# A change to a kernel

A Trainium2 kernel in raw Bass. Each change is traced through the code before it is run; then its result is given, and at the end why.

## The inputs

From the reference program:

~~~python
kernel_name = 'mk_perceiver_d1_seqx_r2_40a6de'
~~~

The reference program's inputs, by name, type and shape:

~~~text
x: float32 [4, 128, 512]
ctx_1024: float32 [4, 2048, 512]
L0_xattn_Wq: float32 [512, 512]
L0_xattn_bq: float32 [512]
L0_xattn_Wk: float32 [512, 512]
L0_xattn_bk: float32 [512]
L0_xattn_Wv: float32 [512, 512]
L0_xattn_bv: float32 [512]
L0_xattn_Wo: float32 [512, 512]
L0_xattn_bo: float32 [512]
L0_attn_Wq: float32 [512, 512]
L0_attn_Wk: float32 [512, 512]
L0_attn_Wv: float32 [512, 512]
L0_attn_Eq: float32 [129, 32]
L0_attn_Ek: float32 [129, 32]
L0_attn_Ev: float32 [129, 32]
L0_ffn_Wq: float32 [512, 512]
L0_ffn_bq: float32 [512]
L0_ffn_Wk: float32 [512, 512]
L0_ffn_bk: float32 [512]
L0_ffn_Wv: float32 [512, 512]
L0_ffn_bv: float32 [512]
L0_ffn_Wp: float32 [512, 512]
L0_ffn_bp: float32 [512]
L0_ffn_Wr: float32 [15, 512]
L0_ffn_br: float32 [15]
L0_ffn_Ws: float32 [2, 512]
L0_ffn_bs: float32 [2]
L0_ffn_temperature: float32 [16, 1, 1]
L0_ffn_query_embedding: float32 [16, 1, 32]
~~~

## The kernel

This version passes the check below. Parts that the changes do not touch are left out, as marked.

~~~python
from contextlib import ExitStack
import concourse.bass as bass
import numpy as np
from concourse import mybir
F32 = mybir.dt.float32
F32R = mybir.dt.float32r
ACT = mybir.ActivationFunctionType
ALU = mybir.AluOpType
AX = mybir.AxisListType
P = 128
B = 4
D = 512
C = D // P
H = 16
HD = D // H
J = P // HD
# ... lines 17 to 19 left out
NR = 15
NG = NR + 2
# ... lines 22 to 24 left out
WIN = P + LB - 1
ROWS = J * WIN
RUN = ROWS - LB + 1
PITCH = ROWS + LB + 4
# ... lines 29 to 32 left out
def program(nc, a, out):
    with ExitStack() as ctx:
# ... lines 35 to 38 left out
        x_res = sb("x_res", [P, B, D])
# ... lines 40 to 58 left out
        k_t = sb("k_t", [P, C, D])
        v_buf = sb("v_buf", [P, 2, B, D])
        extra = sb("extra", [P, 4096])
# ... lines 62 to 65 left out
        bias3 = extra[:, 0:3 * D].rearrange("p (n e) -> p n e", n=3)
        ident = sb("ident", [P, P])
# ... lines 68 to 80 left out
        w_gate = sb("w_gate", [P, C, NG])
        b_gate = sb("b_gate", [P, NG])
        gate = sb("gate", [P, B, NG])
# ... lines 84 to 86 left out
        ps = ctx.enter_context(nc.psum_tensor("ps", [P, 8, 512], F32))
# ... lines 88 to 109 left out
            return 6 if t == 0 and i % 2 else 4
        def v_bank(t, b):
            if (t, b) == (0, 0) or (t == T - 1 and b in (1, 3)):
# ... lines 113 to 118 stand in the diff
                return 6 + w
            return 4 if t + 2 < T else w
        def piece(t, p, n=1):
# ... lines 122 to 134 stand in the diff
        ring = blocks[:, :].rearrange("p g j q -> p (g j q)")
        flat = s_buf[:, :, :, :].rearrange("p n h q -> p (n h q)")
        def staged(n):
            base = n % SLOTS * 2 * ROWS
            return ring[:, base:base + 2 * ROWS].rearrange("p (g j w) -> p g j w", g=2, j=J)
        def rows_of(t):
            return t.rearrange("p (b r) -> p b r", b=B)
        def rk_part(u):
            return rows_of(flat[:, u * B * ROWS:(u + 1) * B * ROWS])
        def rq_part(u):
            slot = u % 3
            if slot == 2:
                return rows_of(extra[:, 0:B * ROWS])
            return rows_of(flat[:, (C + slot) * B * ROWS:(C + slot + 1) * B * ROWS])
        def heads(t):
            return t.rearrange("p b (j w) -> p b j w", j=J)[:, :, :, 0:P]
        lg_all = flat[:, 0:G * ROWS].rearrange("p (u b j w) -> p u b j w", u=C, b=B, j=J)[:, :, :, :, 0:P]
        def lg(u):
            return flat[:, u * B * ROWS:(u + 1) * B * ROWS].rearrange("p (n w) -> p n w", w=WIN)[:, :, 0:P]
        ev_rows = v_buf[:, 1]
        def per_head(t, b):
            return t[:, :].rearrange("p (c b j o) -> p b c j o", c=C, b=B, o=1)[:, b].broadcast_to([P, C, J, HD])
        def by_head(t):
            return t.rearrange("p (c j d) -> p c j d", c=C, j=J)
        q3 = s_buf[:, 1, 0:16, :].rearrange("p (b a) n -> p b (a n)", b=B)
# ... lines 160 to 163 left out
        def lg3(u):
            return s_buf[:, 0, u * H:(u + 1) * H, :]
        def probs_t(u):
            return blocks[:, u * B:(u + 1) * B]
        names = """x_in wq_in wk_in wv_in cols_in bv_in bo_in tab_in ctx_in_0 ctx_in_1 ctx_hi ctx_lo wq_split xq_split wkv_hi wkv_lo wraw_in wodd_in wsplit_hi wsplit_lo wo_lo
            tab_mul ones_done pos_psum pos_done x_hi_done x_lo_done small_in
            ident_done stats_done mv_done eps_done std_done rstd_done ln_done tr_done q_psum qadd_done qblk_done xb_done
# ... lines 171 to 177 stand in the diff
            at_psum at_done at_dve av2 av2_evac av2_t av2_mul av2_done ev2 ev_t ev_mul x2_psum x2_done
            soft_a soft_b soft_c soft_d
            b3_in xp_done
            q3_psum q3_bias q3_sq q3_ss q3_rt q3_rn q3_rsp qe_done q3_done q3t_psum q3t_act q3t_dve k3_psum k3_evac v3_psum v3_done
            lg3_psum max3 sub3 exp3 sum3 rinv3 rexp3 rb_psum ot3_done at3_psum at3_done av3 ot3_evac ot3_hi ot3_lo
            g_psum g_bias g_max g_sub g_exp g_top g_steps y_psum fin_done out_done""".split()
        s = {n: sem(n) for n in names}
        block = ctx.enter_context(nc.Block())
        WEIGHTS = [("Wo1", "kv_psum", k_step(T - 1, C - 1) + 1), ("Wk2", "kv_psum", 8 * T), ("Wq2", "wo_psum", B), ("Wv2", "k2_psum", C),
                   ("Wq3", "q2_psum", C), ("Wk3", "v2_psum", B), ("Wv3", "q3_psum", B), ("Wp3", "k3_psum", C)]
        @block.sync
        def _(sp):
# ... lines 190 to 192 left out
            load(x_res[:], x_rows, "x_in")
# ... lines 194 to 220 left out
            def rel_store(n):
                kind = n // 2 % 2
                sp.wait_ge(s["rk_evac" if kind else "rq_evac"], n // 4 * 2 + n % 2 + 1)
# ... lines 224 to 226 left out
            def rel_load(kind, u):
# ... lines 228 to 230 left out
                rows = bass.AP(scratch.tensor, first, [[B * PITCH - 1, P], [PITCH, B], [1, RUN]])
# ... lines 232 to 256 left out
            for b in range(B):
                sp.wait_ge(s["fin_done"], b + 1)
                sp.dma_start(out[b], x_res[:, b, :]).then_inc(s["out_done"], 16)
            sp.wait_ge(s["out_done"], 16 * B)
        @block.tensor
        def _(pe):
            mm = nc.tensor.matmul
            PARTS = ((0, 0), (0, 1), (1, 0))
            x_parts, w_parts = (x_hi, x_lo), (w_hi, w_lo)
            def transposes(y, k, b):
                pe.wait_ge(s["ln_done"], B * k + b + 1)
                for c in range(C):
                    last = nc.tensor.transpose(ps[:, ln_bank(k, b), c * P:(c + 1) * P], y[:, b, c * P:(c + 1) * P], ident[:])
                last.then_inc(s["tr_done"], 1)
            def proj_t(slot, bank, done, hg, low_ready=None, x_parts=x_parts):
                for n, (u, v) in enumerate(PARTS):
                    if n == 2 and low_ready is not None:
                        pe.wait_ge(s[low_ready[0]], low_ready[1])
                    for c in range(C):
                        last = mm(ps[:, bank, :], w_parts[v][:, slot, c, hg * P:(hg + 1) * P], x_parts[u][:, c, :],
                                  start=n + c == 0, stop=n == 2 and c == C - 1)
                last.then_inc(done, 1)
            def proj_half(slot, bank, done, hg, k):
                terms = [(u, v, c) for u, v in PARTS for c in range(C)]
                for u, v, c in terms[6 * k:6 * k + 6]:
                    last = mm(ps[:, bank, :], w_parts[v][:, slot, c, hg * P:(hg + 1) * P], x_parts[u][:, c, :],
# ... lines 283 to 290 stand in the diff
                last.then_inc(done, 1)
            def residual_in(b):
                if b == 0:
                    pe.wait_ge(s["xb_done"], 1)
                    pe.wait_ge(s["kv_evac"], 8 * T)
                elif b == 1:
                    pe.wait_ge(s["attn_dve"], T + 2)
                mm(ps[:, OUT_BANKS[b], :], ident[:], x_res[:, b, :], start=True, stop=False, skip_group_check=True)
            def out_proj1(c):
                pe.wait_ge(s["x_hi_done"], C + c + 1)
                pe.wait_ge(s["wo_lo"], c + 1)
                lasts = c == C - 1
                for b in range(B):
                    for u, v in PARTS if lasts else PARTS[:2]:
                        if b == 0 and u:
                            pe.wait_ge(s["x_lo_done"], c + 1)
                        last = mm(ps[:, OUT_BANKS[b], :], ctx_parts[1][u][:, c, b * P:(b + 1) * P], w_parts[v][:, 0, c, :],
# ... lines 308 to 310 left out
                if not lasts:
                    pe.wait_ge(s["x_lo_done"], c + 1)
# ... lines 313 to 315 left out
            def out_proj(slot, bank, done, b, x_parts=x_parts, low_ready=None):
                for n, (u, v) in enumerate(PARTS):
                    if n == 2 and low_ready is not None:
                        pe.wait_ge(s[low_ready], b + 1)
# ... lines 320 to 322 left out
                last.then_inc(done, 1)
            def weight_ready(n):
                pe.wait_ge(s["wsplit_lo"], n)
            def project_k(t, i):
# ... lines 327 to 337 left out
                proj_t(0, k_bank(t, i), s["kv_psum"], i, low_ready=("ctx_lo", C * t + C) if i == 0 else None,
                       x_parts=ctx_parts[t % 2])
# ... lines 340 to 351 left out
            def score(t, w):
# ... lines 353 to 360 left out
                for b in range(B):
                    for j in range(J):
                        rows, keys = slice(j * HD, (j + 1) * HD), slice(b * P, (b + 1) * P)
# ... lines 364 to 366 left out
            def attend(t, w):
# ... lines 368 to 383 left out
                bank = av_bank(t, w)
                opens = w >= 2 and t + 2 < T
                probs = piece(t, 2 * w, 2).rearrange("p e (u i q v) -> p (e u) i q v", u=2, i=2, v=2)
                for b in range(B):
                    for j in range(J):
                        h = w * J + j
                        last = mm(ps[j * HD:(j + 1) * HD, bank, b * P:(b + 1) * P], v_of(t)[:, b, h * HD:(h + 1) * HD],
                                  probs[:, j, b // 2, :, b % 2], start=b == 0 and (opens or t == 0),
                                  stop=opens or t == T - 1, skip_group_check=True)
# ... lines 393 to 401 stand in the diff
                if w_part is wq_lo:
                    pe.wait_ge(s["wq_split"], 3)
                for hg in range(C):
                    for c in range(C):
                        mm(ps[:, hg, :], w_part[:, c, hg * P:(hg + 1) * P], xq_hi[:, c, :],
                           start=w_part is wq_hi and c == 0, stop=False, skip_group_check=True)
            pe.wait_ge(s["xq_split"], B)
            for hg in range(C):
                for c in range(C):
                    last = mm(ps[:, hg, :], wq_hi[:, c, hg * P:(hg + 1) * P], xq_lo[:, c, :],
                              start=False, stop=c == C - 1, skip_group_check=True)
# ... lines 413 to 415 left out
            mm(ps[:, 5, 0:2 * P - 1], r_all[0:HD, :], pos_w[0:HD, 0:2 * P - 1], start=True,
# ... lines 417 to 439 left out
            attend(T - 2, 1)
            project_v(T - 1, 3)
# ... lines 442 to 457 stand in the diff
                if hg == 0 and k == 0:
                    pe.wait_ge(s["x1_done"], 1)
                if hg == 0 and k == 1:
                    pe.wait_ge(s["x_lo_done"], 2 * C)
                if k == 0 and hg > 0:
                    pe.wait_ge(s["kf_evac"], hg)
                proj_half(1, 4, s["k2_psum"], hg, k)
# ... lines 465 to 470 stand in the diff
                proj_half(0, 5, s["q2_psum"], hg, k)
            def relative(n):
                hg, kind, part = n // 4, n // 2 % 2, n % 2
                rows_lb, table = (q_lb, 0) if kind else (k_lb, 1)
                if n == 0:
                    pe.wait_ge(s["x1_done"], B)
                elif n % 4 in (1, 2):
                    pe.wait_ge(s["rq_evac"], 2 * hg + n % 4)
                else:
                    pe.wait_ge(s["rk_evac"], 2 * ((n - 1) // 4) + (1 if n % 4 == 3 else 2))
                if part == 0:
                    pe.wait_ge(s["q2_evac" if kind else "kf_evac"], hg + 1)
                for g in (2 * part, 2 * part + 1):
                    for j in range(J):
                        rows = slice(j * HD, (j + 1) * HD)
                        group = rows_lb[rows, hg, g * LB:(g + 1) * LB, :].rearrange("p l b -> p (l b)")
                        window = P - LB * (g + 1)
                        last = mm(ps[:, j, g % 2 * WIN:(g % 2 + 1) * WIN], group, tab[rows, table, window:window + WIN],
                                  start=True, stop=True, skip_group_check=True)
                last.then_inc(s["rel_psum"], 1)
            def values2(b, bank):
                if b == 0:
                    weight_ready(3)
                if b < 2:
                    pe.wait_ge(s["rk_evac"], 2 * C)
                else:
                    pe.wait_ge(s["at_done"], B + b - 1)
                proj_n(1, bank, s["v2_psum"], b)
            def logits(u):
# ... lines 500 to 506 stand in the diff
                    for b in range(B):
                        mm(ps[:, 4 + j, b * P:(b + 1) * P], heads(rq_part(u))[:, b, j, :], ident[:],
                           start=b == 0, stop=False, is_transpose=True, skip_group_check=True)
# ... lines 510 to 517 stand in the diff
                if u < C - 1:
                    pe.wait_ge(s["exp2"], u + 1)
                if u == 0:
                    pe.wait_ge(s["v2_evac"], 2)
                elif u == 2:
                    pe.wait_ge(s["lg_done"], C)
                for b in range(B):
# ... lines 525 to 529 left out
                    for j in range(J):
                        last = nc.tensor.transpose(ps[:, base + b, j * P:(j + 1) * P], lg_all[:, u, b, j, :], ident[:])
# ... lines 532 to 558 left out
            pe.wait_ge(s["v2_evac"], B)
            for hg in range(C):
# ... lines 561 to 564 left out
                for b in range(B):
                    if hg == C - 1:
                        pe.wait_ge(s["at_done"], 2 * B + b + 1)
                    for j in range(J):
                        part = slice((hg * J + j) * HD, (hg * J + j + 1) * HD)
                        last = mm(ps[j * HD:(j + 1) * HD, b, hg * P:(hg + 1) * P], v_buf[:, 1, b, part],
                                  probs_t(hg)[:, b, j, :], start=hg == 0, stop=hg == C - 1, skip_group_check=True)
                    if hg == C - 1:
                        last.then_inc(s["av2"], 1)
# ... lines 574 to 580 stand in the diff
                if bank == 1:
                    for b in range(B):
                        attended_t(b)
                for n in range(8):
                    for i in range(4):
                        l = i * HD + bank * 8 + n
                        last = mm(ps[i * HD:(i + 1) * HD, 4 + bank, n * 64:(n + 1) * 64], ev_rel[:, l, :],
                                  blocks[:, :, :, l].rearrange("p (u b) j -> p b u j", u=C), start=n == 0, stop=n == 7,
                                  skip_group_check=True)
                last.then_inc(s["ev2"], 1)
# ... lines 591 to 612 stand in the diff
            queries3(1)
            transposes(y_ln, 2, 3)
            queries3(2)
            queries3(3)
            def keys3(hg):
# ... lines 618 to 629 stand in the diff
                    for b in range(B):
                        last = nc.tensor.transpose(ps[:, hg, b * P:(b + 1) * P], q3[:, b, hg * P:(hg + 1) * P], ident[:])
                    last.then_inc(s["q3t_psum"], 1)
            def logits3(u):
# ... lines 634 to 639 left out
                for b in range(B):
                    for j in range(J):
                        rows = slice(j * HD, (j + 1) * HD)
                        cols_b = slice(b * P, (b + 1) * P)
# ... lines 644 to 658 stand in the diff
                    pe.wait_ge(s["v3_done"], B)
                    pe.wait_ge(s["sub3"], C)
                pe.wait_ge(s["at3_done"], B * (u + 1))
                for b in range(B):
                    for j in range(J):
                        h = u * J + j
                        last = mm(ps[j * HD:(j + 1) * HD, b, u * P:(u + 1) * P], v_buf[:, 1, b, h * HD:(h + 1) * HD],
                                  probs_t(u)[:, b, j, :], start=u == 0, stop=u == C - 1, skip_group_check=True)
                    if u == C - 1:
                        last.then_inc(s["av3"], 1)
# ... lines 669 to 675 stand in the diff
                if b == 0:
                    weight_ready(7)
                pe.wait_ge(s["ot3_hi"], b + 1)
                out_proj(1, b, s["y_psum"], b, low_ready="ot3_lo")
# ... lines 680 to 685 left out
            values3(0)
            logits3(1)
            values3(1)
# ... lines 689 to 696 stand in the diff
            values3_sum(1)
            attention3_t(3)
            values3_sum(2)
            values3_sum(3)
# ... lines 701 to 707 stand in the diff
            gates(0)
            gates(1)
            final(0)
# ... lines 711 to 716 left out
        def _(act):
            copy = nc.scalar.copy
# ... lines 719 to 721 left out
            def weight_hi(n):
                if n == 1:
                    act.wait_ge(s["wodd_in"], 16)
                else:
                    act.wait_ge(s["wraw_in"], 16 * max(n, 1))
                act.wait_ge(s[WEIGHTS[n][1]], WEIGHTS[n][2])
                copy(w_hi[:, n % 2], weight_raw(n)).then_inc(s["wsplit_hi"], 1)
            def ctx_split(t, b):
# ... lines 730 to 733 left out
                rows = slice(b * P, (b + 1) * P)
                copy(ctx_parts[t % 2][0][:, :, rows], raw_of(t)[:, :, rows]).then_inc(s["ctx_hi"], 1)
# ... lines 736 to 741 left out
            def v_copy(t, b):
# ... lines 743 to 747 left out
                copy(v_of(t)[:, b, :], ps[:, v_bank(t, b), :]).then_inc(s["kv_evac"], 1)
# ... lines 749 to 755 left out
            def late_copy(t, w):
# ... lines 757 to 759 left out
                copy((late if t > 0 else acc)[:, w - 2, :], ps[:, av_bank(t, w), :]).then_inc(s["late_evac"], 1)
# ... lines 761 to 767 left out
            def query_weight(n):
                act.wait_ge(s["wq_in"], 16)
                part = slice(2 * n, 2 * n + 2)
                copy(wq_hi[:, part], wq_raw[:, part]).then_inc(s["wq_split"], 1)
# ... lines 772 to 777 left out
            for b in range(B):
                act.wait_ge(s["tr_done"], b + 1)
                copy(xq_hi[:, :, b * P:(b + 1) * P],
                     ps[:, ln_bank(0, b), :].rearrange("p (c q) -> p c q", c=C)).then_inc(s["x_hi_done"], 1)
            act.wait_ge(s["wk_in"], 16)
            copy(w_hi[:, 0], wk_raw).then_inc(s["wkv_hi"], 1)
# ... lines 784 to 786 left out
            copy(w_hi[:, 1], wv_raw).then_inc(s["wkv_hi"], 1)
# ... lines 788 to 845 left out
            def split_hi(k, b):
                act.wait_ge(s["tr_done"], B * k + b + 1)
                if k == 1:
                    act.wait_ge(s["kv_psum"], 8 * T)
                copy(x_hi[:, :, b * P:(b + 1) * P],
                     ps[:, ln_bank(k, b), :].rearrange("p (c q) -> p c q", c=C)).then_inc(s["x_hi_done"], 1)
# ... lines 852 to 856 left out
            for c in range(C):
                act.wait_ge(s["av_done"], C * (T - 1) + c + 1)
                copy(odd_hi[:, c, :], ps[:, av_bank(T - 1, c), :]).then_inc(s["x_hi_done"], 1)
            def residual1(b):
                act.wait_ge(s["ln_done"], B + b + 1)
                copy(x_res[:, b, :], ps[:, OUT_BANKS[b], :]).then_inc(s["x1_done"], 1)
# ... lines 863 to 874 left out
            def keys2(hg):
                act.wait_ge(s["k2_psum"], hg + 1)
                copy(by_row(k_lb[:, hg]), ps[:, 4, :].rearrange("p (b l) -> p b l", b=B)).then_inc(s["kf_evac"], 1)
            def queries2(hg):
                act.wait_ge(s["q2_psum"], hg + 1)
                copy(by_row(q_lb[:, hg]), ps[:, 5, :].rearrange("p (b l) -> p b l", b=B)).then_inc(s["q2_evac"], 1)
            def relative(n):
                act.wait_ge(s["rel_psum"], n + 1)
                if n >= SLOTS:
                    act.wait_ge(s[f"rel_out_{n % SLOTS}"], 16 * (n // SLOTS))
                copy(staged(n), ps[:, 0:J, 0:2 * WIN].rearrange("p j (g w) -> p g j w", g=2)).then_inc(s["rk_evac"], 1)
            def values2(b, bank):
                act.wait_ge(s["v2_psum"], b + 1)
                copy(v_buf[:, 1, b, :], ps[:, bank, :]).then_inc(s["v2_evac"], 1)
# ... lines 889 to 898 left out
            def at_copy(u):
# ... lines 900 to 903 left out
                for b in range(B):
                    act.wait_ge(s["at_psum"], B * u + b + 1)
                    copy(probs_t(u)[:, b], ps[:, base + b, :].rearrange("p (j l) -> p j l", j=J)).then_inc(s["at_done"], 1)
# ... lines 907 to 922 left out
            weight_hi(4)
# ... lines 924 to 928 left out
            for b in range(B):
                act.wait_ge(s["av2"], b + 1)
                copy(k_t[:, b, :], ps[:, b, :]).then_inc(s["av2_evac"], 1)
            weight_hi(5)
            def residual2(b):
                act.wait_ge(s["ln_done"], 2 * B + b + 1)
                copy(x_res[:, b, :], ps[:, b, :]).then_inc(s["x2_done"], 1)
# ... lines 936 to 945 stand in the diff
            def square3(b):
                act.wait_ge(s["q3_bias"], b + 1)
# ... lines 948 to 954 stand in the diff
                nc.scalar.activation(q3_t[:, hg, :], ps[:, hg, :], ACT.Identity,
                                     bias=cols[:, 3, hg:hg + 1]).then_inc(s["q3t_act"], 1)
            def exp3(u):
                act.wait_ge(s["sub3"], u + 1)
                if u >= SUMS:
                    nc.scalar.activation(lg3(u), lg3(u), ACT.Exp, scale=SCALE).then_inc(s["exp3"], 1)
                    return
                for n in range(H):
                    last = nc.scalar.activation(lg3(u)[:, n, :], lg3(u)[:, n, :], ACT.Exp, scale=SCALE,
                                                accum_out=rsum[:, u * H + n:u * H + n + 1])
                last.then_inc(s["exp3"], 1)
# ... lines 966 to 977 stand in the diff
            queries3_t(0)
            queries3_t(1)
            keys3(2)
            keys3(3)
            weight_hi(7)
# ... lines 983 to 990 left out
            for b in range(B):
                act.wait_ge(s["av3"], b + 1)
                copy(k_t[:, b, :], ps[:, b, :]).then_inc(s["ot3_evac"], 1)
            for b in range(B):
                act.wait_ge(s["ot3_done"], b + 1)
                copy(x_hi[:, b, :], k_t[:, b, :]).then_inc(s["ot3_hi"], 1)
            act.wait_ge(s["g_sub"], 2)
            nc.scalar.activation(gate[:], gate[:], ACT.Exp).then_inc(s["g_exp"], 1)
        @block.gpsimd
        def _(pool):
            pool.memset(ident[:], 0.0).then_inc(s["ident_done"], 1)
# ... lines 1002 to 1005 left out
            def v_bias(t, b):
                pool.wait_ge(s["kv_evac"], v_step(t, b) + 1)
                v = v_of(t)[:, b, :]
                pool.tensor_tensor(v, v, bv_all, ALU.add).then_inc(s["v_ready"], 1)
            def ctx_split(t, b):
                pool.wait_ge(s["ctx_hi"], B * t + b + 1)
                rows = slice(b * P, (b + 1) * P)
# ... lines 1013 to 1018 left out
            def out_weight_lo(c):
                pool.wait_ge(s["wsplit_hi"], 1)
                done = pool.tensor_tensor(w_lo[:, 0, c], raw[:, c], w_hi[:, 0, c], ALU.subtract)
                done.then_inc(s["wo_lo"], 1)
# ... lines 1023 to 1030 left out
            def normalise(t):
                pool.wait_ge(s["r_sbuf"], t + 1)
                for p in range(8 - POOL_PIECES if t < T - 1 else 5, 8):
                    part = pairs(t, p, 1)
                    pool.tensor_tensor(part, part, spread(r_all, 4), ALU.mult).then_inc(s["attn_pool"], 1)
            def late_add(t, w):
# ... lines 1037 to 1039 left out
                pool.tensor_tensor(acc[:, w - 2, :], acc[:, w - 2, :], late[:, w - 2, :], ALU.add).then_inc(s["acc_done"], 1)
# ... lines 1041 to 1045 left out
            pool.tensor_tensor(x_res[:], x_res[:], bo, ALU.add).then_inc(s["xb_done"], 1)
# ... lines 1047 to 1073 left out
            for b in range(B):
                pool.wait_ge(s["ev_t"], b + 1)
                pool.tensor_tensor(by_head(ev_rows[:, b, :]), by_head(ev_rows[:, b, :]), per_head(rinv, b),
                                   ALU.mult).then_inc(s["ev_mul"], 1)
# ... lines 1078 to 1080 left out
            pool.tensor_tensor(x_res[:], x_res[:], bp, ALU.add).then_inc(s["xp_done"], 1)
# ... lines 1082 to 1085 left out
        def _(dve):
            tt = nc.vector.tensor_tensor
# ... lines 1088 to 1091 left out
            def normalised(k, b):
                y = y_ln0 if k == 0 else y_ln
                dve.wait_ge(s["std_done"], B * k + b + 1)
                nc.vector.reciprocal(rstd[:, b:b + 1], rstd[:, b:b + 1]).then_inc(s["rstd_done"], 1)
                dve.wait_ge(s["rstd_done"], B * k + b + 1)
                nc.vector.tensor_scalar(y[:, b, :], ln_source(k, b), mean_var[:, b, 0:1], rstd[:, b:b + 1],
                                        ALU.subtract, ALU.mult).then_inc(s["ln_done"], 1)
            def split_lo(k, b):
                dve.wait_ge(s["x_hi_done"], B * (k + 1) + b + 1)
                cols_b = slice(b * P, (b + 1) * P)
                tt(x_lo[:, :, cols_b], ps[:, ln_bank(k, b), :].rearrange("p (c q) -> p c q", c=C), x_hi[:, :, cols_b],
                   ALU.subtract).then_inc(s["x_lo_done"], 1)
# ... lines 1104 to 1111 left out
            tt(wq_lo[:], wq_raw, wq_hi[:], ALU.subtract).then_inc(s["wq_split"], 1)
            for b in range(B):
                dve.wait_ge(s["x_hi_done"], b + 1)
# ... lines 1115 to 1119 left out
            tt(pos_w[0:HD, 0:2 * P - 1], tab[0:HD, 1, 0:2 * P - 1], tab[0:HD, 2, 0:2 * P - 1],
               ALU.mult).then_inc(s["tab_mul"], 1)
            dve.wait_ge(s["cols_in"], 16)
            nc.vector.tensor_scalar(q_add[:], cols[:, 0, :], SCALE, None, ALU.mult).then_inc(s["qadd_done"], 1)
            dve.wait_ge(s["wkv_hi"], 1)
            tt(w_lo[:, 0], wk_raw, w_hi[:, 0], ALU.subtract).then_inc(s["wkv_lo"], 1)
            for b in range(B):
                dve.wait_ge(s["ctx_hi"], b + 1)
                rows = slice(b * P, (b + 1) * P)
                tt(x_lo[:, :, rows], raw[:, :, rows], x_hi[:, :, rows], ALU.subtract).then_inc(s["ctx_lo"], 1)
            dve.wait_ge(s["wkv_hi"], 2)
            tt(w_lo[:, 1], wv_raw, w_hi[:, 1], ALU.subtract).then_inc(s["wkv_lo"], 1)
# ... lines 1132 to 1135 left out
            nc.vector.scalar_tensor_tensor(soft[:, 0], temp[:], -1.0, temp[:], ALU.mult, ALU.min).then_inc(s["soft_a"], 1)
# ... lines 1137 to 1150 left out
            def early_maximum(t, k):
# ... lines 1152 to 1154 left out
                tt(m_ps, m_ps, m_next[:, k % 2, :], ALU.max).then_inc(s["m_steps"], 1)
            def late_maximum(t):
# ... lines 1157 to 1160 left out
                tt(m_all[:], m_ps, m_next[:, 1, :], ALU.max).then_inc(s["m_sbuf"], 1)
                tt(m_ps, m_ps, m_next[:, 1, :], ALU.max).then_inc(s["m_psum"], 1)
            def subtract(t):
                dve.wait_ge(s["m_psum"], t + 1)
                for u in range(3):
                    part = pairs(t, 2 * u, 2)
                    tt(part, part, m_wide.broadcast_to([P, 8, P, 2]), ALU.subtract).then_inc(s["sub_dve"], 1)
            def total(t, k):
# ... lines 1169 to 1172 left out
                nc.vector.tensor_reduce(r_ps if k == 0 else z_next[:, k % 2, :], over_pairs(t, p, n), AX.XY,
                                        ALU.add).then_inc(s["sum_done"], 1)
            def inverse(t):
                dve.wait_ge(s["sum_done"], 3 * t + 2)
                tt(r_ps, r_ps, z_next[:, 1, :], ALU.add).then_inc(s["z_steps"], 1)
# ... lines 1178 to 1180 left out
                tt(r_ps, r_ps, z_next[:, 0, :], ALU.add).then_inc(s["z_steps"], 1)
# ... lines 1182 to 1187 left out
            def normalise(t):
                dve.wait_ge(s["r_psum"], t + 1)
                for p, n in ((0, 2),) if t < T - 1 else ((0, 2), (2, 2), (4, 1)):
                    part = pairs(t, p, n)
                    tt(part, part, r_wide.broadcast_to([P, 4 * n, P, 2]), ALU.mult).then_inc(s["attn_dve"], 1)
# ... lines 1193 to 1214 left out
            for c in range(C):
                dve.wait_ge(s["x_hi_done"], C + c + 1)
                tt(odd_lo[:, c, :], ps[:, av_bank(T - 1, c), :], odd_hi[:, c, :], ALU.subtract).then_inc(s["x_lo_done"], 1)
# ... lines 1218 to 1231 left out
            nc.vector.scalar_tensor_tensor(soft[:, 0], temp[:], 0.0, soft[:, 2], ALU.max, ALU.add).then_inc(s["soft_d"], 1)
            dve.wait_ge(s["soft_d"], 1)
            tt(cols[:, 3, :], cols[:, 3, :], soft[:, 0, H:H + C], ALU.mult).then_inc(s["qe_done"], 1)
            def relative(n):
                dve.wait_ge(s["rel_psum"], n + 1)
                if n >= SLOTS:
                    dve.wait_ge(s[f"rel_out_{n % SLOTS}"], 16 * (n // SLOTS))
                for g in range(2):
                    window = P - LB * (n % 2 * 2 + g + 1)
                    p_w = pos_w[:, window:window + WIN].rearrange("p (o w) -> p o w", o=1).broadcast_to([P, J, WIN])
                    done = tt(staged(n)[:, g], ps[:, 0:J, g * WIN:(g + 1) * WIN], p_w, ALU.add)
                done.then_inc(s["rq_evac"], 1)
            def keys(t, b):
                return t[:, b * H:(b + 1) * H].rearrange("p (h o) -> p h o", o=1).broadcast_to([P, H, P])
            def add2(u):
# ... lines 1247 to 1249 left out
                tt(part, ps[:, 4:8, :].rearrange("p j (b m) -> p b j m", b=B), part, ALU.add).then_inc(s["lg_done"], 1)
            def softmax2(u):
# ... lines 1252 to 1254 left out
                if u < C - 1:
                    tt(lg(u), lg(u), keys(rmax, u), ALU.subtract).then_inc(s["sub2"], 1)
                    return
                top = rmax[:, u * H:(u + 1) * H]
                nc.vector.tensor_scalar(top, top, -SCALE, None, ALU.mult).then_inc(s["sub2"], 1)
# ... lines 1260 to 1268 stand in the diff
            softmax2(1)
            add2(2)
            softmax2(2)
# ... lines 1272 to 1274 left out
            for b in range(B):
                dve.wait_ge(s["at_psum"], 2 * B + b + 1)
                nc.vector.tensor_copy(probs_t(2)[:, b],
                                      ps[:, 4 + b, :].rearrange("p (j l) -> p j l", j=J)).then_inc(s["at_dve"], 1)
# ... lines 1279 to 1282 left out
            dve.wait_ge(s["rinv2"], 1)
            dve.wait_ge(s["x1_done"], B)
            for b in range(B):
# ... lines 1286 to 1292 stand in the diff
                cols_ev = ps[:, 4:8, :].rearrange("p a n -> p (a n)").rearrange("p (l n) -> p n l", l=HD)
                nc.vector.transpose(ev_rows[:, b, :].rearrange("p (n d) -> p n d", d=HD),
                                    cols_ev[:, b * H:(b + 1) * H, :]).then_inc(s["ev_t"], 1)
            def moments2(b):
                dve.wait_ge(s["x2_psum"], b + 1)
                moments(2, b)
            for b in range(B):
                ev_transpose(b)
# ... lines 1301 to 1325 stand in the diff
                top = rmax[:, u * H:(u + 1) * H]
                nc.vector.tensor_reduce(top.rearrange("p (b j) -> p b j", b=B), part, AX.X, ALU.max).then_inc(s["max3"], 1)
                dve.wait_ge(s["max3"], u + 1)
                wide = top.rearrange("p (b j o) -> p b j o", b=B, o=1).broadcast_to([P, B, J, P])
                tt(lg3(u).rearrange("p (b j) m -> p b j m", b=B), part, wide, ALU.subtract).then_inc(s["sub3"], 1)
            def total3(u):
                dve.wait_ge(s["exp3"], u + 1)
                nc.vector.tensor_reduce(rsum[:, u * H:(u + 1) * H], lg3(u), AX.X, ALU.add).then_inc(s["sum3"], 1)
# ... lines 1334 to 1340 stand in the diff
            dve.wait_ge(s["b3_in"], 16)
            bias_q3(0)
# ... lines 1343 to 1352 left out
            tt(r3.rearrange("p (b h) -> p b h", b=B), rinv[:, :].rearrange("p (b h) -> p b h", b=B),
               soft[:, 0:1, 0:H].broadcast_to([P, B, H]), ALU.mult).then_inc(s["q3_rsp"], 1)
            dve.wait_ge(s["q3_rsp"], 1)
            for b in range(B):
                dst = q3[:, b, :].rearrange("p (h d) -> p h d", d=HD)
                tt(dst, dst, r3[:, b * H:(b + 1) * H].rearrange("p (h o) -> p h o", o=1).broadcast_to([P, H, HD]),
                   ALU.mult).then_inc(s["q3_done"], 1)
            dve.wait_ge(s["qe_done"], 1)
            for hg in (2, 3):
                dve.wait_ge(s["q3t_psum"], hg + 1)
                nc.vector.tensor_scalar(q3_t[:, hg, :], ps[:, hg, :], cols[:, 3, hg:hg + 1], None,
                                        ALU.add).then_inc(s["q3t_dve"], 1)
# ... lines 1365 to 1378 left out
            for b in range(B):
                nc.vector.tensor_copy(by_head(v_buf[:, 0, b, :]), per_head(rinv, b)).then_inc(s["rexp3"], 1)
# ... lines 1381 to 1385 left out
            scaled3(3)
            scaled3_lo(2)
# ... lines 1388 to 1394 stand in the diff
            nc.vector.tensor_reduce(gtmp[:, :, 1], shared, AX.X, ALU.max).then_inc(s["g_max"], 1)
            dve.wait_ge(s["g_max"], 2)
            tt(routed, routed, gtmp[:, :, 0:1].broadcast_to([P, B, NR]), ALU.subtract).then_inc(s["g_sub"], 1)
            tt(shared, shared, gtmp[:, :, 1:2].broadcast_to([P, B, 2]), ALU.subtract).then_inc(s["g_sub"], 1)
            dve.wait_ge(s["g_exp"], 1)
            for b in range(B):
                nc.vector.max(top8[:, b, :], gate[:, b, 0:NR]).then_inc(s["g_top"], 1)
            nc.vector.tensor_reduce(gtmp[:, :, 2], routed, AX.X, ALU.add).then_inc(s["g_steps"], 1)
            nc.vector.tensor_reduce(gtmp[:, :, 3], shared, AX.X, ALU.add).then_inc(s["g_steps"], 1)
            dve.wait_ge(s["g_top"], B)
            nc.vector.tensor_reduce(gtmp[:, :, 4], top8[:, :, 0:3], AX.X, ALU.add).then_inc(s["g_steps"], 1)
# ... lines 1406 to 1408 left out
            tt(shared, shared, gtmp[:, :, 3:4].broadcast_to([P, B, 2]), ALU.mult).then_inc(s["g_steps"], 1)
            nc.vector.scalar_tensor_tensor(gtmp[:, :, 4], gtmp[:, :, 4], 3.0, gtmp[:, :, 2], ALU.mult,
                                           ALU.mult).then_inc(s["g_steps"], 1)
            dve.wait_ge(s["g_steps"], 6)
            tt(gtmp[:, :, 5], gate[:, :, NR], gate[:, :, NR + 1], ALU.add).then_inc(s["g_steps"], 1)
            nc.vector.scalar_tensor_tensor(gtmp[:, :, 6], gate[:, :, NR + 1], 2.0, gtmp[:, :, 4], ALU.mult,
                                           ALU.mult).then_inc(s["g_steps"], 1)
            dve.wait_ge(s["g_steps"], 8)
            nc.vector.scalar_tensor_tensor(gtmp[:, :, 7], gate[:, :, NR], 2.0, gtmp[:, :, 5], ALU.mult,
                                           ALU.mult).then_inc(s["g_steps"], 1)
            dve.wait_ge(s["g_steps"], 9)
            tt(rstd[:], gtmp[:, :, 6], gtmp[:, :, 7], ALU.add).then_inc(s["g_steps"], 1)
            dve.wait_ge(s["g_steps"], 10)
            dve.wait_ge(s["xp_done"], 1)
            for b in range(B):
                dve.wait_ge(s["y_psum"], b + 1)
                nc.vector.scalar_tensor_tensor(x_res[:, b, :], ps[:, b, :], rstd[:, b:b + 1], x_res[:, b, :],
                                               ALU.mult, ALU.add).then_inc(s["fin_done"], 1)
# ... lines 1427 to 1462 left out
~~~

## The check

Each version is built for the chip and then run in the instruction-level simulator with its race detector on. The run must end, and the outputs must be finite and agree with the reference within bounds. A version can fail by a data race, a semaphore race, a deadlock, NaN or inf, wrong values, a read of memory that it has not written, or a refusal by the build. The simulator fills memory that was never written with NaN and refuses most reads of bytes that still belong to an earlier tile. The race detector takes semaphore waits and drains, with what follows from them, as order. Queue order serves between TensorE's matmuls and transposes, except in the row-tile case below; on another engine it does not order a compute instruction's write after an earlier compute instruction's read, whatever the distance. It also counts as data races, when nothing orders them, two engines on one PSUM bank and 32-partition quadrant, reads included; two matmuls from different row tiles of one tiling mode into one bank and quadrant; and two Pool instructions in which different Q7 cores both read or both write the same 16 partitions, the cores being counted from each operand's start partition. A wait on an engine's compute instruction covers its earlier compute instructions. Most reads of SBUF or PSUM bytes last written under another tensor's name are refused, padding included.

## Change 1, to the kernel above

~~~diff
--- before.py
+++ after.py
@@ -113,6 +113,7 @@
                 return 4
             return 6 if t == 0 or (t, b) == (1, 0) else 0
         OUT_BANKS = (4, 5, 0, 1)
+        THIRD_BANKS = (7, 5, 6, 4)
         LN_BANKS = (2, 3, 6, 7)
         def av_bank(t, w):
             if w < 2:
@@ -122,13 +123,16 @@
             return pieces[:, t % 2, p:p + n, :]
         y_ln0, y_ln = v_buf[:, 1], v_buf[:, 0]
         def ln_bank(k, b):
-            return (4 + b, LN_BANKS[b], 4 + b)[k]
+            return (4 + b, LN_BANKS[b], (4, 5, 6, 4)[b])[k]
         def ln_source(k, b):
             return (x_res[:, b, :], ps[:, OUT_BANKS[b], :], ps[:, b, :])[k]
         wq_raw, wk_raw, wv_raw = (half(0, 16 * n, 16 * n + 16) for n in range(3))
         pos_w = tab[:, 2, :]
         k_lb = v_buf[:, 0].rearrange("p b n -> p (b n)").rearrange("p (h l b) -> p h l b", h=C, b=B)
         q_lb = k_t[:, :, :].rearrange("p h (l b) -> p h l b", b=B)
+        def q_rows(hg):
+            spare, at = (extra, B * ROWS) if hg < 2 else (flat, 6 * B * ROWS)
+            return spare[:, at + hg % 2 * D:at + hg % 2 * D + D]
         def by_row(t):
             return t.rearrange("p l b -> p b l")
         scratch = nc.dram_tensor("rel_scratch", (2, C, LG * GROUP), F32, kind="Internal").ap()
@@ -171,7 +175,7 @@
             kv_psum kv_evac v_ready s_psum s_evac max_done m_steps m_psum m_sbuf sub_dve sub_pool exp_done
             sum_done z_steps r_sbuf r_psum attn_dve attn_pool av_first av_done late_evac acc_done
             wo_psum x1_done
-            ev_in kf_evac q2_psum q2_evac k2_psum v2_psum v2_evac rel_psum rq_evac rk_evac
+            ev_in kf_evac qr_evac q2_psum q2_evac k2_psum v2_psum v2_evac rel_psum rq_evac rk_evac
             rel_out_0 rel_out_1 rel_out_2 rel_out_3 rel_out_4 rel_out_5
             rq_in_0 rq_in_1 rq_in_2 rq_in_3 rk_in_0 rk_in_1 rk_in_2 rk_in_3
             lg_psum lg_done max2 sub2 exp2 sum2 rinv2
@@ -283,8 +287,10 @@
                               start=(u, v, c) == terms[0], stop=(u, v, c) == terms[-1], skip_group_check=True)
                 if k == 1:
                     last.then_inc(done, 1)
-            def proj_n(slot, bank, done, b, x_parts=x_parts):
+            def proj_n(slot, bank, done, b, x_parts=x_parts, low_ready=None):
                 for n, (u, v) in enumerate(PARTS):
+                    if n == 2 and low_ready is not None:
+                        pe.wait_ge(s[low_ready[0]], low_ready[1])
                     for c in range(C):
                         last = mm(ps[:, bank, :], x_parts[u][:, c, b * P:(b + 1) * P], w_parts[v][:, slot, c, :],
                                   start=n + c == 0, stop=n == 2 and c == C - 1)
@@ -393,9 +399,14 @@
                     if w == C - 1 and b == 0:
                         last.then_inc(s["av_first"], 1)
                 last.then_inc(s["av_done"], 1)
+            def keep_warm(bank, n):
+                for _ in range(n):
+                    mm(ps[:, bank, 0:P], ident[:], ident[:], start=True, stop=True, skip_group_check=True)
             pe.wait_ge(s["ident_done"], 2)
+            keep_warm(0, 22)
             for b in range(B):
                 transposes(y_ln0, 0, b)
+                keep_warm(0, 2)
             pe.wait_ge(s["x_hi_done"], C)
             pe.wait_ge(s["wq_split"], 2)
             for w_part in (wq_hi, wq_lo):
@@ -442,16 +453,22 @@
             for w in range(2, C):
                 gather(w)
                 attend(T - 2, w)
-            for b in (0, 2, 3):
-                residual_in(b)
+            residual_in(0)
+            residual_in(2)
+            keep_warm(1, 20)
+            residual_in(3)
             for w in range(C):
                 if w == C - 1:
                     residual_in(1)
                 attend(T - 1, w)
             for c in range(C):
                 out_proj1(c)
-            for b in range(B):
-                transposes(y_ln, 1, b)
+            transposes(y_ln, 1, 0)
+            keep_warm(LN_BANKS[3], 3)
+            transposes(y_ln, 1, 1)
+            keep_warm(LN_BANKS[3], 3)
+            transposes(y_ln, 1, 2)
+            transposes(y_ln, 1, 3)
             weight_ready(1)
             pe.wait_ge(s["x_hi_done"], 3 * C)
             def keys2(hg, k):
@@ -465,6 +482,7 @@
             def queries2(hg, k):
                 if k == 0 and hg > 0:
                     pe.wait_ge(s["q2_evac"], hg)
+                    pe.wait_ge(s["qr_evac"], hg)
                 if k == 0 and hg == 0:
                     weight_ready(2)
                     pe.wait_ge(s["x1_done"], 2)
@@ -500,7 +518,7 @@
                 pe.wait_ge(s[f"rq_in_{u}"], 16)
                 if u == 0:
                     pe.wait_ge(s["kf_evac"], C)
-                    pe.wait_ge(s["q2_evac"], C)
+                    pe.wait_ge(s["qr_evac"], C)
                 else:
                     pe.wait_ge(s["lg_done"], u)
                 for j in range(J):
@@ -510,8 +528,8 @@
                 for b in range(B):
                     for j in range(J):
                         rows = slice(j * HD, (j + 1) * HD)
-                        last = mm(ps[:, 4 + j, b * P:(b + 1) * P], q_lb[rows, u, :, b], k_lb[rows, u, :, b],
-                                  start=False, stop=True, skip_group_check=True)
+                        last = mm(ps[:, 4 + j, b * P:(b + 1) * P], q_rows(u)[rows, b * P:(b + 1) * P],
+                                  k_lb[rows, u, :, b], start=False, stop=True, skip_group_check=True)
                 last.then_inc(s["lg_psum"], 1)
             def attention_t(u):
                 base = 0 if u < 2 else 4
@@ -574,7 +592,8 @@
             def attended_t(b):
                 pe.wait_ge(s["av2_evac"], b + 1)
                 for hg in range(C):
-                    last = nc.tensor.transpose(ps[:, b, hg * P:(hg + 1) * P], k_t[:, b, hg * P:(hg + 1) * P], ident[:])
+                    last = mm(ps[:, b, hg * P:(hg + 1) * P], k_t[:, b, hg * P:(hg + 1) * P], ident[:],
+                              start=hg == 0, stop=False, is_transpose=True, skip_group_check=True)
                 last.then_inc(s["av2_t"], 1)
             pe.wait_ge(s["ev_in"], 16)
             for bank in range(4):
@@ -591,22 +610,20 @@
             def queries3(b):
                 if b == 0:
                     weight_ready(4)
-                pe.wait_ge(s["x_lo_done"], 2 * C + b + 1)
-                proj_n(0, 4 + b, s["q3_psum"], b)
-            def residual2(b):
+                if b == 0:
+                    pe.wait_ge(s["x_hi_done"], 3 * C + 1)
+                else:
+                    pe.wait_ge(s["x_lo_done"], 2 * C + b + 1)
+                proj_n(0, THIRD_BANKS[b], s["q3_psum"], b, low_ready=("x_lo_done", 2 * C + 1) if b == 0 else None)
+            def table_values(b):
                 pe.wait_ge(s["av2_done"], b + 1)
-                mm(ps[:, b, :], ident[:], x_res[:, b, :], start=True, stop=False, skip_group_check=True)
-            def table_values(b):
                 pe.wait_ge(s["ev_mul"], b + 1)
                 mm(ps[:, b, :], ident[:], ev_rows[:, b, :], start=False, stop=True,
                    skip_group_check=True).then_inc(s["x2_psum"], 1)
             for b in range(B):
-                residual2(b)
+                table_values(b)
             pe.wait_ge(s["ev_t"], B)
-            for b in range(3):
-                table_values(b)
             transposes(y_ln, 2, 0)
-            table_values(3)
             transposes(y_ln, 2, 1)
             queries3(0)
             transposes(y_ln, 2, 2)
@@ -618,12 +635,12 @@
                 if hg == 0:
                     weight_ready(5)
                 pe.wait_ge(s["q3_bias"], hg + 1)
-                proj_t(1, 4 + hg, s["k3_psum"], hg)
+                proj_t(1, THIRD_BANKS[hg], s["k3_psum"], hg)
             def values3(b):
                 if b == 0:
                     weight_ready(6)
                 pe.wait_ge(s["k3_evac"], b + 1)
-                proj_n(0, 4 + b, s["v3_psum"], b)
+                proj_n(0, THIRD_BANKS[b], s["v3_psum"], b)
             def queries3_t():
                 pe.wait_ge(s["q3_done"], B)
                 for hg in range(C):
@@ -644,15 +661,15 @@
                         last = mm(ps[:, j, cols_b], q3_t[rows, u, cols_b], k_t[rows, u, cols_b], start=True, stop=True,
                                   skip_group_check=True)
                 last.then_inc(s["lg3_psum"], 1)
-            def attention3_t(u):
+            def attention3_t(u, batches=range(B)):
                 pe.wait_ge(s["exp3"], u + 1)
-                for b in range(B):
+                for b in batches:
                     if u == 0:
                         pe.wait_ge(s["v3_done"], b + 1)
                     else:
                         pe.wait_ge(s["at3_done"], B * (u - 1) + b + 1)
                     for j in range(J):
-                        last = nc.tensor.transpose(ps[:, 4 + b, j * P:(j + 1) * P], lg3(u)[:, b * J + j, :], ident[:])
+                        last = nc.tensor.transpose(ps[:, THIRD_BANKS[b], j * P:(j + 1) * P], lg3(u)[:, b * J + j, :], ident[:])
                     last.then_inc(s["at3_psum"], 1)
             def values3_sum(u):
                 if u == 0:
@@ -669,7 +686,7 @@
             def gates(b):
                 pe.wait_ge(s["ot3_done"], b + 1)
                 for hg in range(C):
-                    last = mm(ps[:, 4 + b, 0:NG], k_t[:, b, hg * P:(hg + 1) * P], w_gate[:, hg, :],
+                    last = mm(ps[:, THIRD_BANKS[b], 0:NG], k_t[:, b, hg * P:(hg + 1) * P], w_gate[:, hg, :],
                               start=hg == 0, stop=hg == C - 1)
                 last.then_inc(s["g_psum"], 1)
             def final(b):
@@ -689,8 +706,9 @@
             values3(2)
             logits3(2)
             values3(3)
-            attention3_t(0)
+            attention3_t(0, range(B - 1))
             logits3(3)
+            attention3_t(0, range(B - 1, B))
             attention3_t(1)
             attention3_t(2)
             values3_sum(0)
@@ -701,7 +719,7 @@
             for b in range(B):
                 pe.wait_ge(s["rexp3"], b + 1)
                 for hg in range(C):
-                    last = nc.tensor.transpose(ps[:, 4 + b, hg * P:(hg + 1) * P], v_buf[:, 0, b, hg * P:(hg + 1) * P],
+                    last = nc.tensor.transpose(ps[:, THIRD_BANKS[b], hg * P:(hg + 1) * P], v_buf[:, 0, b, hg * P:(hg + 1) * P],
                                                ident[:])
                 last.then_inc(s["rb_psum"], 1)
             pe.wait_ge(s["small_in"], 64)
@@ -936,10 +954,10 @@
             ln_std(2, 0)
             ln_std(2, 1)
             split_hi(2, 0)
+            split_hi(2, 1)
             ln_std(2, 2)
-            split_hi(2, 1)
+            split_hi(2, 2)
             ln_std(2, 3)
-            split_hi(2, 2)
             split_hi(2, 3)
             for b in range(B):
                 residual2(b)
@@ -948,7 +966,7 @@
                 nc.scalar.activation(sq3[:, b, :], q3[:, b, :], ACT.Square).then_inc(s["q3_sq"], 1)
             def keys3(hg):
                 act.wait_ge(s["k3_psum"], hg + 1)
-                nc.scalar.activation(k_t[:, hg, :], ps[:, 4 + hg, :], ACT.Identity,
+                nc.scalar.activation(k_t[:, hg, :], ps[:, THIRD_BANKS[hg], :], ACT.Identity,
                                      bias=cols[:, 2, hg:hg + 1]).then_inc(s["k3_evac"], 1)
             def queries3_t(hg):
                 act.wait_ge(s["q3t_psum"], hg + 1)
@@ -966,12 +984,12 @@
             def at3_copy(u):
                 for b in range(B):
                     act.wait_ge(s["at3_psum"], B * u + b + 1)
-                    copy(probs_t(u)[:, b], ps[:, 4 + b, :].rearrange("p (j q) -> p j q", j=J)).then_inc(s["at3_done"], 1)
+                    copy(probs_t(u)[:, b], ps[:, THIRD_BANKS[b], :].rearrange("p (j q) -> p j q", j=J)).then_inc(s["at3_done"], 1)
             for b in range(B):
                 square3(b)
-            weight_hi(6)
             act.wait_ge(s["q3_ss"], B)
             nc.scalar.activation(rsum[:], rsum[:], ACT.Sqrt).then_inc(s["q3_rt"], 1)
+            weight_hi(6)
             keys3(0)
             keys3(1)
             act.wait_ge(s["qe_done"], 1)
@@ -1260,9 +1278,13 @@
             def total2(u):
                 dve.wait_ge(s["exp2"], u + 1 if u < C - 1 else C - 1 + B)
                 nc.vector.tensor_reduce(rsum[:, u * H:(u + 1) * H], lg(u), AX.X, ALU.add).then_inc(s["sum2"], 1)
+            def query_rows(hg):
+                dve.wait_ge(s["q2_evac"], hg + 1)
+                nc.vector.tensor_copy(q_rows(hg), ps[:, 5, :]).then_inc(s["qr_evac"], 1)
             for hg in range(C):
                 relative(4 * hg)
                 relative(4 * hg + 1)
+                query_rows(hg)
             add2(0)
             softmax2(0)
             add2(1)
@@ -1286,7 +1308,7 @@
                 dve.wait_ge(s["av2_t"], b + 1)
                 tt(by_head(ps[:, b, :]), by_head(ps[:, b, :]), per_head(rinv, b), ALU.mult).then_inc(s["av2_mul"], 1)
                 dve.wait_ge(s["av2_mul"], b + 1)
-                tt(x_res[:, b, :], ps[:, b, :], x_res[:, b, :], ALU.add).then_inc(s["av2_done"], 1)
+                tt(ps[:, b, :], ps[:, b, :], x_res[:, b, :], ALU.add).then_inc(s["av2_done"], 1)
             def ev_transpose(b):
                 if b == 0:
                     dve.wait_ge(s["ev2"], 4)
@@ -1301,25 +1323,25 @@
             moments2(0)
             moments2(1)
             normalised(2, 0)
+            normalised(2, 1)
             moments2(2)
-            normalised(2, 1)
             split_lo(2, 0)
-            moments2(3)
             normalised(2, 2)
             split_lo(2, 1)
+            moments2(3)
             normalised(2, 3)
             split_lo(2, 2)
             split_lo(2, 3)
             def bias_q3(b):
                 dve.wait_ge(s["q3_psum"], b + 1)
-                tt(q3[:, b, :], ps[:, 4 + b, :], bias3[:, 0, :], ALU.add).then_inc(s["q3_bias"], 1)
+                tt(q3[:, b, :], ps[:, THIRD_BANKS[b], :], bias3[:, 0, :], ALU.add).then_inc(s["q3_bias"], 1)
             def squares3(b):
                 dve.wait_ge(s["q3_sq"], b + 1)
                 nc.vector.tensor_reduce(rsum[:, b * H:(b + 1) * H], sq3[:, b, :].rearrange("p (h d) -> p h d", d=HD), AX.X,
                                         ALU.add).then_inc(s["q3_ss"], 1)
             def bias_v3(b):
                 dve.wait_ge(s["v3_psum"], b + 1)
-                tt(v_buf[:, 1, b, :], ps[:, 4 + b, :], bias3[:, 1, :], ALU.add).then_inc(s["v3_done"], 1)
+                tt(v_buf[:, 1, b, :], ps[:, THIRD_BANKS[b], :], bias3[:, 1, :], ALU.add).then_inc(s["v3_done"], 1)
             def softmax3(u):
                 dve.wait_ge(s["lg3_psum"], u + 1)
                 part = ps[:, 0:J, :].rearrange("p j (b m) -> p b j m", b=B)
@@ -1334,7 +1356,7 @@
             def scaled3(b):
                 dve.wait_ge(s["ot3_evac"], b + 1)
                 dve.wait_ge(s["rb_psum"], b + 1)
-                tt(k_t[:, b, :], k_t[:, b, :], ps[:, 4 + b, :], ALU.mult).then_inc(s["ot3_done"], 1)
+                tt(k_t[:, b, :], k_t[:, b, :], ps[:, THIRD_BANKS[b], :], ALU.mult).then_inc(s["ot3_done"], 1)
             def scaled3_lo(b):
                 dve.wait_ge(s["ot3_hi"], b + 1)
                 tt(x_lo[:, b, :], k_t[:, b, :], x_hi[:, b, :], ALU.subtract).then_inc(s["ot3_lo"], 1)
@@ -1388,7 +1410,7 @@
             scaled3_lo(3)
             for b in range(B):
                 dve.wait_ge(s["g_psum"], b + 1)
-                tt(gate[:, b, :], ps[:, 4 + b, 0:NG], b_gate[:], ALU.add).then_inc(s["g_bias"], 1)
+                tt(gate[:, b, :], ps[:, THIRD_BANKS[b], 0:NG], b_gate[:], ALU.add).then_inc(s["g_bias"], 1)
             dve.wait_ge(s["g_bias"], B)
             routed, shared = gate[:, :, 0:NR], gate[:, :, NR:NG]
             nc.vector.tensor_reduce(gtmp[:, :, 0], routed, AX.X, ALU.max).then_inc(s["g_max"], 1)
~~~

### Trace

1. Hunks in diff order.
   - `THIRD_BANKS = (7, 5, 6, 4)` is new. `ln_bank(2, b)` becomes 4, 5, 6, 4. `q_rows` is a view of `extra` (hg 0, 1) or `flat` (hg 2, 3).
   - New semaphore `qr_evac`. `proj_n` gains `low_ready`.
   - `keep_warm`: bank 0 at the start, bank 1 among the `residual_in` calls, bank 7 among the k=1 transposes.
   - `queries2` and `logits` wait on `qr_evac`; `logits` takes `q_rows(u)` in place of `q_lb`.
   - `attended_t`: `start` only at hg 0. PE `residual2` goes; `table_values` waits `av2_done`.
   - Third block: 4+b becomes `THIRD_BANKS[b]` on PE, ACT and DVE. `attention3_t(0)` is cut around `logits3(3)`.
   - ACT: `split_hi(2, ·)` order, and `weight_hi(6)` after the Sqrt.
   - DVE: `query_rows`; the `av2_done` add now writes PSUM; the `moments2`/`normalised` order.

2. `keep_warm(0, 22)` follows `pe.wait_ge(s["ident_done"], 2)`, so `ident` is written. Apart from the `keep_warm(0, 2)` calls, bank 0 is next written by the query projection with `start=w_part is wq_hi and c == 0`, which clears the bits and overwrites. The k=0 transposes and their readers use banks 4 to 7. Closed.

3. `keep_warm(1, 20)`: can anyone still read bank 1? `residual_in(3)` writes that bank (`OUT_BANKS[3]` = 1) with no wait of its own, relying on `residual_in(0)`'s `xb_done` and `kv_evac` 8T. Both still stand before the new matmuls. `attend(T-2, 2..3)` uses banks 2 and 3. `residual_in(3)` then starts afresh. Closed by `pe.wait_ge(s["kv_evac"], 8 * T)`.

4. `keep_warm(LN_BANKS[3], 3)` is bank 7, formerly first written there after `ln_done` 8. `av_bank(T-1, 1)` = 7 is read by ACT into `odd_hi` and by DVE into `odd_lo`. `out_proj1` waits `x_lo_done` c+1 for each c, and the DVE subtraction itself waited on `x_hi_done`. At c=1 both readers are finished. `transposes(y_ln, 1, 3)` overwrites later on the same engine. Closed.

5. `q_rows` sizes. HD is 32 and J is 4. Windows `P - LB * (g + 1)` for four groups give LB 32, so WIN is 159, ROWS 636 and B*ROWS 2544. In `extra`, columns 2544 to 3568 lie inside 4096 and clear of `rq_part` slot 2 (0:2544). In `flat`, 6*2544 = 15264 up to 16288. `lg3(3)` reaches row 64 of 128 columns, so two halves are 16384 and this fits. `rq_part` slots 0 and 1 end at 15264, and `lg_all` ends by 10176. No overlap within the block.

6. Earlier and later owners of those bytes. `query_rows(hg)` waits `q2_evac`, hence an ACT copy, hence `q2_psum`, which PE raises after every `attend` and `out_proj1`; first-block reads by PE are behind it. The later owner of `extra` may be the `ev_in` load; its wait is left out. Any load over `rq_part(2)` must follow PE's `logits(2)`, and PE reads `q_rows(0)` and `q_rows(1)` before that. `q_rows(2)` and `q_rows(3)` have no successors in the printed lines.

7. Bank 5: ACT copies it, then DVE after `dve.wait_ge(s["q2_evac"], hg + 1)`, so the two reads never meet. PE's next write waits `qr_evac` hg: 1, 2, 3. `logits(0)` writes banks 4 to 7 after `qr_evac` 4. `values2` banks are left out; its first two calls wait on `rk_evac` 2C (banks 0 to 3), and `attention_t(0)`, base 0, waits `v2_evac` 2, which points to banks 0 to 3.

8. Contents: bank 5 is (b, q) as ACT's `"p (b l) -> p b l"` shows, so `q_rows(u)[rows, b*P:(b+1)*P]` equals `q_lb[rows, u, :, b]`. Row slices of both operands agree, and the banks differ by j. DVE reading PSUM into SBUF is legal.

9. Can `qr_evac` deadlock? DVE's `query_rows(hg)` stands after `relative(4*hg+1)`, so PE must issue that one before `queries2(hg+1, 0)`. The PE sequence is left out. `relative(4*hg+4)` needs `kf_evac`, so key halves come first; four projection halves spread over four relatives in that order would put `queries2` behind `relative(4*hg+1)`. No printed line contradicts this; some risk remains.

10. The seeded accumulation: will `table_values`, with `start=False`, add to DVE's data? The Trainium skill (PSUM) says that engine writes leave the written bits alone, and a matmul without the first flag adds only where the bit is set. With a start on each transpose, only the last 128 columns would stay set. Now hg 0 starts: bits of bank b are cleared and columns 0:128 set; hg 1, 2, 3 find clear bits, overwrite and set theirs. The page exempts only 1- and 2-byte transposes from setting bits; these are fp32, the form `logits` already accumulates upon. All 512 columns are set, and nothing else on PE writes banks 0 to 3 before `table_values`. DVE reads with the group open; the same page says that hardware allows a synchronised read in mid-group, and these transposes carry `skip_group_check=True`. It adds.

11. Orders there. The add reads PSUM after `av2_mul` b+1, has one PSUM input, and writes the same elements. `table_values(b)` waits both `av2_done` and `ev_mul`. `x_res` is now read only by DVE, and ACT's `residual2` write comes after `ln_done` 2B+b+1, later on DVE. The value is (attended + x1) + table, as before.

12. Bank 4 twice in LN 2. PE order: T0 to 4, T1 to 5, Q0 to 7, T2 to 6, Q1 to 5, T3 to 4, Q2 to 6, Q3 to 4. Before T0, `ev_t` B frees banks 4 to 7. T3 must follow both readers of T0: Q0's low part waits `x_lo_done` 2C+1 = 9, which is `split_lo(2, 0)`, itself after `x_hi_done` 13. Q1 waits 10 for bank 5, Q2 11, Q3 12. Closed by `low_ready=("x_lo_done", 2 * C + 1)`. The high matmuls of Q0 read only `x_hi` of b 0, after `x_hi_done` 13.

13. Cycle test over that stretch. `normalised(2, 1)` needs `ln_std(2, 1)`, which is before any `split_hi`. `split_lo(2, 0)` needs T0, after `ln_done` 9. `normalised(2, 2)` needs `ln_std(2, 2)`, behind `split_hi(2, 1)`, T1, `ln_done` 10: already issued. `normalised(2, 3)` needs `ln_std(2, 3)`, behind `split_hi(2, 2)`, T2, Q0's `x_lo_done` 9 and `ln_done` 11: already issued; `moments2(3)` precedes it. `split_lo(2, 3)` needs T3, behind Q1's `x_lo_done` 10. No cycle.

14. Third-block banks: `bias_q3`, `keys3`, `bias_v3`, `at3_copy`, `scaled3` and the gate bias all index `THIRD_BANKS` with the index of their writer, and the waits (`q3_bias` hg+1, `k3_evac` b+1, `v3_done` b+1, `at3_done`) name that same index. The map is one to one.

15. `logits3(3)` now precedes the last quarter of `attention3_t(0)`; `at3_psum` still counts in b order. Logits reuse banks 0 to 3 after `softmax3`, whose printed waits are `lg3_psum` and `max3`, not ACT. The unseen DVE order could matter only if a `total3` preceded `softmax3(2)`.

16. `weight_hi(6)` behind the Sqrt waits for `q3_ss`, fed by `squares3` from ACT's `square3`; neither needs weight 6 in printed lines. The split order 5, 6, 7 holds.

17. Weighing: the riskiest access is `table_values` onto DVE-written PSUM, closed by `start=hg==0` in `attended_t`; next is bank 4 reuse, closed by `x_lo_done` 9. What remains is the unseen PE order around `qr_evac`. The forecast is a pass.

Verdict before the run: it passes the check (chance of passing: 86 in 100).

### Result

The version passed the check. It also gave the right result on a Trainium2 chip.

## Why change 1 passed

A near version failed with a data race:

~~~text
PsumBankConflict: PSUM bank conflict (core 0): PE WRITE(ps) and the earlier DVE READ(ps) both use PSUM bank 5, partitions 0-31, and nothing orders them: the earlier instruction is DVE instruction #432 and engine PE is only synchronized with DVE instructions through #431.
Prior Instruction I-8683 : DVE TensorTensor wait:S[x_hi_done]>=14 out=[dt.float32r@x_lo_set+128:[[2048, 128], [512, 4], [1, 128]]] in=[dt.float32@ps_set+2560:[[4096, 128], [1, 512]], dt.float32r@x_hi_set+128:[[2048, 128], [512, 4], [1, 128]]] op=AluOpType.subtract  update:S[x_lo_done]++1
[cut]
~~~

From that version to this one:

~~~diff
--- before.py
+++ after.py
@@ -611,6 +611,9 @@
                 if b == 0:
                     weight_ready(4)
-                pe.wait_ge(s["x_hi_done"], 3 * C + b + 1)
-                proj_n(0, THIRD_BANKS[b], s["q3_psum"], b, low_ready=("x_lo_done", 2 * C + b + 1))
+                if b == 0:
+                    pe.wait_ge(s["x_hi_done"], 3 * C + 1)
+                else:
+                    pe.wait_ge(s["x_lo_done"], 2 * C + b + 1)
+                proj_n(0, THIRD_BANKS[b], s["q3_psum"], b, low_ready=("x_lo_done", 2 * C + 1) if b == 0 else None)
             def table_values(b):
                 pe.wait_ge(s["av2_done"], b + 1)
~~~

The tightest place is the query projection of the third block. `THIRD_BANKS = (7, 5, 6, 4)` and `ln_bank(2, b)` = 4, 5, 6, 4 coincide for b = 1, 2, 3: Q1 writes bank 5, where DVE's `split_lo(2, 1)` still reads the transposed rows. Only Q0 writes a bank, 7, that holds none of them.

So only b = 0 may start on `x_hi_done` 13 with `low_ready` 9. The others keep `pe.wait_ge(s["x_lo_done"], 2 * C + b + 1)` in front of the first matmul: 10, 11, 12.

The near version let every b start on `x_hi_done` 3C+b+1 and wait for `x_lo_done` only before the third part. Its message names the pair: a PE write to bank 5 and the DVE subtract waiting on `x_hi_done`>=14, which is `split_lo(2, 1)` (PSUM offset 2560 = 5 × 512); PE was synchronised only through #431. `x_hi_done` orders ACT's copy, not DVE's read.

The kernel before the change had the whole `x_lo_done` wait before `proj_n` for every b. The rule comes from the check and the message: two engines on one bank and quadrant must be ordered. The Trainium skill (PSUM) also records TensorE-write against VectorE-read as a hardware collision. A chip run of the near version: not run. The changed version itself was right on a chip.

The trace in hindsight. The forecast was right. Step 12 decided it: it lists the order T0, T1, Q0, T2, Q1, T3, Q2, Q3 with their banks, and the waits 9, 10, 11, 12, which recount correctly; 10, 11 and 12 are the very waits the near version weakened, while 9 stands before Q0's low part in both. Step 10 properly closes the other delicate change, PSUM data written by DVE and then added to.



Step 7 (banks of `values2`), step 9 (PE order around `qr_evac`), step 6 (the `ev_in` load) and step 15 (DVE order) rested on left-out lines. The pass settles for the simulator that none of these races or hangs.

To carry over. When a matmul is allowed to start before its low part is ready, check whether its output bank and quadrant still hold the data the low part is being computed from; a late wait is enough only where the output bank or quadrant is a different one.
